# A change to a kernel

A Trainium2 kernel in Tile. Each change is traced through the code before it is run; then its result is given, and at the end why.

## The inputs

From the reference program:

~~~python
kernel_name = 'mk_adj_resnorm_d2_adj_512_c753b2'
def setup_inputs(seed: int = 0):
    np.random.seed(seed)
    _w = jnp.asarray
    def _rec_inputs():
        import jax
        import jax.numpy as jnp
        _gk = jax.random.key(seed)
        x = 7.22e-05 + 1 * jax.random.normal(jax.random.fold_in(_gk, 1), (128, 128, 512), jnp.float32)
        _w = (1.0 + jnp.arange(128, dtype=jnp.float32)) ** -0.5
        _w = _w / _w.mean()
        _pij = jnp.clip(0.03125 * _w[:, None] * _w[None, :], 0.0, 1.0)
        _a = jax.random.uniform(jax.random.fold_in(_gk, 2), (128, 128, 128)) < _pij
        adj = _a.astype(jnp.int32)
        return x, adj
    x, adj = _rec_inputs()
    def _L0_gnn_setup():
        import jax, jax.numpy as jnp
        import numpy as np
        EMBED_DIM = 512
        N_HEADS = 8
        HEAD_DIM = EMBED_DIM // N_HEADS
        NEG_INF = -1000000000.0
        key = jax.random.key(seed)
        ks = jax.random.split(key, 10)
        bs, n_agents = (64, 256)
        inputs = jax.random.normal(ks[0], (bs, n_agents, EMBED_DIM), dtype=jnp.float32)
        adj = jax.random.randint(ks[1], (bs, n_agents, n_agents), 0, 2, dtype=jnp.int32)
        s = 1.0 / np.sqrt(EMBED_DIM)
        Wq = jax.random.normal(ks[2], (EMBED_DIM, EMBED_DIM), dtype=jnp.float32) * s
        Wk = jax.random.normal(ks[3], (EMBED_DIM, EMBED_DIM), dtype=jnp.float32) * s
        Wv = jax.random.normal(ks[4], (EMBED_DIM, EMBED_DIM), dtype=jnp.float32) * s
        Wo = jax.random.normal(ks[5], (EMBED_DIM, EMBED_DIM), dtype=jnp.float32) * s
        bq = jnp.zeros((EMBED_DIM,), jnp.float32)
        bk = jnp.zeros((EMBED_DIM,), jnp.float32)
        bv = jnp.zeros((EMBED_DIM,), jnp.float32)
        bo = jnp.zeros((EMBED_DIM,), jnp.float32)
        return {'inputs': inputs, 'adj': adj, 'Wq': Wq, 'bq': bq, 'Wk': Wk, 'bk': bk, 'Wv': Wv, 'bv': bv, 'Wo': Wo, 'bo': bo}
    _L0_gnn_all = _L0_gnn_setup()
    _L0_gnn_in = {k: v for k, v in _L0_gnn_all.items() if k in ('Wq', 'bq', 'Wk', 'bk', 'Wv', 'bv', 'Wo', 'bo', )}
    del _L0_gnn_all
    def _L1_gnn_setup():
        import jax, jax.numpy as jnp
        import numpy as np
        ALPHA = 0.2
        def _leaky(x):
            return jnp.where(x >= 0, x, ALPHA * x)
        key = jax.random.key(seed)
        k1, k2, k3, k4 = jax.random.split(key, 4)
        B, N, F_in, F_out = (4, 2048, 512, 512)
        h = jax.random.normal(k1, (B, N, F_in), dtype=jnp.float32)
        W = jax.random.normal(k2, (F_in, F_out), dtype=jnp.float32) * 0.05
        a = jax.random.normal(k3, (2 * F_out, 1), dtype=jnp.float32) * 0.05
        adj = jax.random.randint(k4, (B, N, N), 0, 2, dtype=jnp.int32)
        return {'h': h, 'W': W, 'a': a, 'adj': adj}
    _L1_gnn_all = _L1_gnn_setup()
    _L1_gnn_in = {k: v for k, v in _L1_gnn_all.items() if k in ('W', 'a', )}
    del _L1_gnn_all
    return {
        "x": x,
        "adj": adj,
        "L0_gnn_Wq": _L0_gnn_in["Wq"],
        "L0_gnn_bq": _L0_gnn_in["bq"],
        "L0_gnn_Wk": _L0_gnn_in["Wk"],
        "L0_gnn_bk": _L0_gnn_in["bk"],
        "L0_gnn_Wv": _L0_gnn_in["Wv"],
        "L0_gnn_bv": _L0_gnn_in["bv"],
        "L0_gnn_Wo": _L0_gnn_in["Wo"],
        "L0_gnn_bo": _L0_gnn_in["bo"],
        "L1_gnn_W": _L1_gnn_in["W"],
        "L1_gnn_a": _L1_gnn_in["a"],
    }
~~~

## The kernel

This version passes the check below.

~~~python
from contextlib import ExitStack
import concourse.bass as bass
import concourse.tile as tile
from concourse import mybir
from concourse.masks import make_identity
from concourse._compat import with_exitstack
F32 = mybir.dt.float32
BF16 = mybir.dt.bfloat16
I32 = mybir.dt.int32
AF = mybir.ActivationFunctionType
ALU = mybir.AluOpType
AX = mybir.AxisListType
PSUM = bass.MemoryType.PSUM
H = 8
GROUP = 4
EPS = 1e-5
ALPHA = 0.2
BIG = -1e30
@with_exitstack
def kernel_body(
    ctx: ExitStack,
    tc: tile.TileContext,
    x: bass.AP,
    adj: bass.AP,
    Wq: bass.AP,
    bq: bass.AP,
    Wk: bass.AP,
    bk: bass.AP,
    Wv: bass.AP,
    bv: bass.AP,
    Wo: bass.AP,
    bo: bass.AP,
    W1: bass.AP,
    a1: bass.AP,
    out: bass.AP,
):
    nc = tc.nc
    B, P, D = x.shape
    assert P == 128 and B % GROUP == 0 and D == 4 * P
    NC = D // P
    HD = D // H
    HALF = D // 2
    QSCALE = 1.0 / float(HD) ** 0.5
    const = ctx.enter_context(tc.tile_pool(name="const", bufs=1))
    big = ctx.enter_context(tc.tile_pool(name="big", bufs=2))
    work = ctx.enter_context(tc.tile_pool(name="work", bufs=1))
    small = ctx.enter_context(tc.tile_pool(name="small", bufs=3))
    dram = ctx.enter_context(tc.tile_pool(name="dram", bufs=3, space=bass.MemoryType.DRAM))
    ps_mm = ctx.enter_context(tc.tile_pool(name="ps_mm", bufs=5, space=PSUM))
    ps_st = ctx.enter_context(tc.tile_pool(name="ps_st", bufs=1, space=PSUM))
    def psum(name):
        return ps_mm.tile([P, D], F32, name=name, tag="mm")
    ident = const.tile([P, P], F32, name="ident")
    make_identity(nc, ident)
    mhalf = const.tile([P, 1], F32, name="mhalf")
    nc.gpsimd.memset(mhalf, -0.5)
    b_rows = small.tile([2 * NC, P], F32, name="b_rows", tag="e", bufs=1)
    nc.scalar.dma_start(b_rows[:NC, :], bq.rearrange("(c p) -> c p", p=P))
    nc.scalar.dma_start(b_rows[NC:, :], bv.rearrange("(c p) -> c p", p=P))
    b_cols = const.tile([P, 2, NC], F32, name="b_cols")
    p_b = psum("p_b")
    nc.tensor.transpose(p_b[:, : 2 * NC], b_rows, ident[: 2 * NC, : 2 * NC])
    nc.vector.tensor_scalar_mul(b_cols[:, 0, :], p_b[:, :NC], QSCALE)
    nc.vector.tensor_copy(b_cols[:, 1, :], p_b[:, NC : 2 * NC])
    def strassen_weight(w, t, queue, spread_rows=True, scale=None, extend=None):
        width = t[0].shape[-1]
        b12 = work.tile([P, 2, width], F32, name="b12", tag="z")
        blocks = {(0, 0): t[0], (1, 0): t[1], (0, 1): b12, (1, 1): t[2]}
        for (k, o), dst in blocks.items():
            if spread_rows:
                rows = w.rearrange("(q k c i) (o f) -> k o q i c f", q=4, k=2, c=2, o=2)
                for q in range(4):
                    queue.dma_start(dst[32 * q : 32 * q + 32, :, :HALF], rows[k, o, q])
            else:
                rows = w.rearrange("(k c p) (o f) -> k o p c f", k=2, c=2, o=2)
                queue.dma_start(dst[:, :, :HALF], rows[k, o])
            if scale is not None:
                nc.vector.tensor_scalar_mul(dst, dst, scale)
        if extend is not None:
            extend(blocks)
        nc.vector.tensor_sub(t[4], b12, t[0])
        nc.vector.tensor_sub(t[6], t[2], b12)
        nc.vector.tensor_sub(t[5], t[2], t[4])
        nc.vector.tensor_sub(t[3], t[1], t[5])
    wq = const.tile([P, 7, 2, HALF], F32, name="wq")
    wk = const.tile([P, 7, 2, HALF], F32, name="wk")
    wo = const.tile([P, 7, 2, HALF], F32, name="wo")
    w1 = const.tile([P, 7, 2, HALF + 1], F32, name="w1")
    wv = dram.tile([7, P, 2, HALF], F32, name="wv", bufs=1)
    def load_wq():
        strassen_weight(Wq, [wq[:, n] for n in range(7)], nc.scalar, scale=QSCALE)
    def load_wk():
        strassen_weight(Wk, [wk[:, n] for n in range(7)], nc.sync)
    def load_wv():
        tiles = [big.tile([P, 2, 2, HALF], F32, name="wv_t", tag="v", bufs=3) for _ in range(3)]
        tiles.append(work.tile([P, 2, 2, HALF], F32, name="wv_t", tag="paT"))
        t = [tiles[n // 2][:, n % 2] for n in range(7)]
        strassen_weight(Wv, t, nc.sync)
        for n in range(7):
            nc.sync.dma_start(wv[n], t[n])
    def load_wo():
        strassen_weight(Wo, [wo[:, n] for n in range(7)], nc.sync, spread_rows=False)
        bo_b = work.tile([P, D], F32, name="bo_b", tag="y")
        nc.sync.dma_start(bo_b, bo.partition_broadcast(P))
        rows = work.tile([P, NC, P], F32, name="bv_rows", tag="z")
        nc.vector.tensor_copy(rows, b_cols[:, 1, :].unsqueeze(2).to_broadcast([P, NC, P]))
        p = psum("p_bo")
        parts = [(0, 0, 0), (0, 1, 1), (1, 0, 0), (1, 4, 0), (1, 2, 1)]
        for o, n, k in parts:
            for c in range(2):
                nc.tensor.matmul(
                    p[:, o * HALF : (o + 1) * HALF],
                    rows[:, 2 * k + c, :],
                    wo[:, n, c, :],
                    start=o == 0 and n == 0 and c == 0,
                    stop=True,
                    skip_group_check=True,
                )
        nc.vector.tensor_add(bo_b, bo_b, p)
        nc.vector.tensor_sub(bo_b[:, HALF:], bo_b[:, HALF:], bo_b[:, :HALF])
        for n in range(3):
            row = slice(32 * n, 32 * n + 1)
            part = work.tile([P, D], BF16, name="b_part", tag="z")
            nc.vector.tensor_copy(part, bo_b)
            nc.vector.tensor_copy(bias_rows[row, :], part[row, :])
            nc.vector.tensor_sub(bo_b, bo_b, part)
    bias_rows = const.tile([96, D], BF16, name="bias_rows")
    nc.gpsimd.memset(bias_rows, 0.0)
    ones = const.tile([96, P], BF16, name="ones")
    nc.gpsimd.memset(ones, 1.0)
    def load_w1():
        a_b = work.tile([P, 2, D], F32, name="a_b", tag="paz")
        nc.sync.dma_start(
            a_b.rearrange("p s f -> p (s f)"),
            a1.rearrange("f o -> (f o)").partition_broadcast(P),
        )
        def extend(blocks):
            sums = small.tile([P, 2, 2, 2, 2], F32, name="wa", bufs=1)
            for (k, o), block in blocks.items():
                for c in range(2):
                    for s in range(2):
                        scr = work.tile([P, HALF], F32, name="wa_scr", tag="y")
                        nc.vector.scalar_tensor_tensor(
                            scr,
                            block[:, c, :HALF],
                            1.0,
                            a_b[:, s, o * HALF : (o + 1) * HALF],
                            op0=ALU.mult,
                            op1=ALU.mult,
                            accum_out=sums[:, s, k, o, c : c + 1],
                        )
            for (k, o), block in blocks.items():
                for c in range(2):
                    nc.vector.tensor_add(
                        block[:, c, HALF:],
                        sums[:, o, k, 0, c : c + 1],
                        sums[:, o, k, 1, c : c + 1],
                    )
        strassen_weight(W1, [w1[:, n] for n in range(7)], nc.sync, extend=extend)
    X, XT, XS, Q, K, V, MF, PA, OT, X1T, X1, WH, ATT = ({} for _ in range(13))
    def spread(src):
        z = work.tile([P, 4, P], F32, name="xz", bufs=3)
        block = src.rearrange("(a i) (q e) -> q i a e", i=32, q=4)
        for q in range(4):
            nc.sync.dma_start(z[32 * q : 32 * q + 32], block[q])
        return z
    def transpose_blocks(dst, z):
        nc.vector.transpose(
            dst.rearrange("p c (a i) -> p a c i", i=32),
            z.rearrange("p a (c i) -> p a c i", i=32),
        )
    def load_x(b):
        X[b] = spread(x[b])
    def load_residual(b):
        X1[b] = work.tile([P, D], F32, name="x1", bufs=7)
        nc.sync.dma_start(X1[b], x[b])
    def transpose_x(b):
        g, j = divmod(b, GROUP)
        if j == 0:
            XT[g] = big.tile([P, NC, GROUP * P], F32, name="xT")
        transpose_blocks(XT[g][:, :, j * P : (j + 1) * P], X.pop(b))
        if j == GROUP - 1:
            sums = big.tile([P, 3, 2, 2 * P], F32, name="xS")
            XS[g] = left_blocks(XT[g], sums)
    def left_blocks(xT, sums):
        xt = xT.rearrange("p (i c) (h t) -> p i h c t", i=2, h=2)
        a11, a12, a21, a22 = (xt[:, i, h] for h in range(2) for i in range(2))
        nc.gpsimd.tensor_add(sums[:, 0], a21, a22)
        nc.gpsimd.tensor_sub(sums[:, 1], sums[:, 0], a11)
        nc.gpsimd.tensor_sub(sums[:, 2], a11, a21)
        nc.gpsimd.tensor_sub(a21, a12, sums[:, 1])
        return (a11, a12, a21, a22, sums[:, 0], sums[:, 1], sums[:, 2])
    def strassen(bank, multiply, read, add):
        p, t = {}, {}
        def p1():
            p["y"] = bank("y")
            multiply(p["y"], 0, True)
            t[0] = read("t0", p["y"], 0)
        def p5():
            p["w"] = bank("w")
            multiply(p["w"], 4, True)
        def p6():
            multiply(p["y"], 5, False)
            t[2] = read("t2", p["y"], 1)
        def p2():
            p["x"] = bank("x")
            multiply(p["x"], 1, True)
            add(0, 0, p["x"], t[0])
        def p7():
            multiply(p["y"], 6, False)
            t[3] = read("t3", p["y"], 1)
            add(1, 1, p["w"], t[3])
        def p4():
            multiply(p["y"], 3, False)
            add(1, 0, p["y"], None)
        def p3():
            multiply(p["w"], 2, False)
            add(0, 1, p["w"], t[2])
        return [p1, p5, p6, p2, p7, p4, p3]
    def copy_out(dst, p, o, bias):
        if bias is None:
            nc.scalar.copy(dst, p)
            return
        for m in range(2):
            col = bias[:, 2 * o + m : 2 * o + m + 1]
            nc.scalar.activation(dst[:, m, :], p[:, m, :], AF.Identity, bias=col)
    def group_product(g, turn, weight, out, transposed_out, bias=None):
        def bank(role):
            tag = "abc"[("ywx".index(role) - turn) % 3]
            return ps_st.tile([P, 2, 2 * P], F32, name=f"st_{role}", tag=tag)
        def multiply(p, n, start):
            w, xs = weight(n), XS[g][n]
            for m in range(2):
                cols = slice(m * P, (m + 1) * P)
                for kc in range(2):
                    lhs, rhs = xs[:, kc, cols], w[:, kc, :]
                    if transposed_out:
                        lhs, rhs = w[:, kc, cols], xs[:, kc, :]
                    nc.tensor.matmul(
                        p[:, m, :],
                        lhs,
                        rhs,
                        start=start and m == 0 and kc == 0,
                        stop=True,
                        skip_group_check=True,
                    )
        def read(name, p, o):
            t = work.tile([P, 2, 2 * P], F32, name=f"st_{name}")
            copy_out(t, p, o, bias)
            return t
        def add(h, o, p, t):
            if t is None:
                copy_out(out(h, o), p, o, bias)
            else:
                nc.vector.tensor_add(out(h, o), p, t)
        return strassen(bank, multiply, read, add)
    def products(g):
        for h in range(2):
            Q[g, h] = big.tile([P, NC, HALF], F32, name="qT", bufs=4)
            K[g, h] = big.tile([P, NC, HALF], F32, name="kT", bufs=3)
            V[g, h] = big.tile([P, 2, D], F32, name="v", bufs=3)
        def features_first(dst):
            return lambda h, o: dst[g, h][:, 2 * o : 2 * o + 2, :]
        def tokens_first(dst):
            return lambda h, o: dst[g, h][:, :, o * HALF : (o + 1) * HALF]
        ring, todo = {}, [0, 4, 5, 1, 6, 3, 2]
        def fetch():
            if todo:
                n = todo.pop(0)
                ring[n] = work.tile([P, 2, HALF], F32, name="wv_n", bufs=3)
                nc.sync.dma_start(ring[n], wv[n])
        def fetched(n):
            fetch()
            return ring.pop(n)
        chains = [
            group_product(g, 3 * g, lambda n: wq[:, n], features_first(Q), True, b_cols[:, 0, :]),
            group_product(g, 3 * g + 1, lambda n: wk[:, n], features_first(K), True),
            group_product(g, 3 * g + 2, fetched, tokens_first(V), False),
        ]
        fetch_first = chains[1][3]
        def with_fetch():
            fetch_first()
            fetch()
            fetch()
        chains[1][3] = with_fetch
        order = chains[0][:5]
        for n in range(3):
            if n < 2:
                order.append(chains[n + 1][0])
            order += chains[n][5:]
            if n < 2:
                order += chains[n + 1][1:5]
        return order
    def pair_product(xs, w, add, bias=None):
        width = w.shape[-1]
        def multiply(p, n, start):
            if start and bias is not None and n in (0, 4):
                cols = slice(0, HALF) if n == 0 else slice(HALF, D)
                nc.tensor.matmul(
                    p[:, :width], ones, bias[:, cols], start=True, stop=True, skip_group_check=True
                )
                start = False
            for kc in range(2):
                nc.tensor.matmul(
                    p[:, :width],
                    xs[n][:, kc, :],
                    w[:, n, kc, :],
                    start=start and kc == 0,
                    stop=True,
                    skip_group_check=True,
                )
        def read_out(name, p, o):
            t = work.tile([P, HALF + 1], F32, name=f"pr_{name}")
            nc.scalar.copy(t[:, :width], p[:, :width])
            return t[:, :width]
        return strassen(
            lambda role: psum(f"p_{role}"),
            multiply,
            read_out,
            lambda h, o, p, t: add(h, o, p[:, :width], t),
        )
    def mask(b):
        a = small.tile([P, P], I32, name="adj", bufs=2)
        nc.sync.dma_start(a, adj[b])
        MF[b] = small.tile([P, P], F32, name="mf", bufs=9)
        nc.scalar.copy(MF[b], a)
        nc.vector.tensor_scalar(MF[b], MF[b], 0.0, BIG, ALU.is_le, ALU.mult)
    def scores(b):
        q, k = (a[b // GROUP, b % GROUP // 2] for a in (Q, K))
        cols = slice(b % 2 * P, (b % 2 + 1) * P)
        lg = [psum(f"lg{r}").rearrange("p (c k) -> p c k", c=NC) for r in range(2)]
        for c in range(NC):
            for r in range(2):
                rows = slice(r * HD, (r + 1) * HD)
                nc.tensor.matmul(
                    lg[r][:, c, :], q[rows, c, cols], k[rows, c, cols], start=True, stop=True
                )
        pa = work.tile([P, 4, H, 32], F32, name="pa")
        by_head = pa.rearrange("p b h k -> p h b k")
        for r in range(2):
            nc.vector.tensor_add(
                by_head[:, r * NC : (r + 1) * NC],
                lg[r].rearrange("p c (b k) -> p c b k", b=4),
                MF[b].rearrange("p (b k) -> p b k", b=4).unsqueeze(1).to_broadcast([P, NC, 4, 32]),
            )
        nmax = small.tile([P, H], F32, name="nmax")
        nc.vector.tensor_reduce(nmax, by_head, AX.XY, ALU.max, negate=True)
        sums = small.tile([P, H], F32, name="sums")
        rs = small.tile([P, H], F32, name="rs")
        for half in range(2):
            heads = slice(half * NC, (half + 1) * NC)
            for h in range(half * NC, (half + 1) * NC):
                nc.scalar.activation(
                    pa[:, :, h, :],
                    pa[:, :, h, :],
                    AF.Exp,
                    bias=nmax[:, h : h + 1],
                    accum_out=sums[:, h : h + 1],
                )
            nc.vector.reciprocal(rs[:, heads], sums[:, heads])
        for h in range(H):
            nc.scalar.activation(
                pa[:, :, h, :], pa[:, :, h, :], AF.Copy, scale=rs[:, h : h + 1]
            )
        PA[b] = pa
    def spread_pa(b):
        d = dram.tile([P, 4, H * 32], F32, name="pa_dram")
        nc.sync.dma_start(d, PA[b].rearrange("p b h k -> p b (h k)"))
        PA[b] = work.tile([P, 4, H * 32], F32, name="paz")
        block = d.rearrange("(a i) b e -> b i a e", i=32)
        for k in range(4):
            nc.sync.dma_start(PA[b][32 * k : 32 * k + 32], block[k])
    def attend(b):
        paT = work.tile([P, H, P], F32, name="paT")
        nc.vector.transpose(
            paT.rearrange("p h (a i) -> p a h i", i=32),
            PA.pop(b).rearrange("p a (h k) -> p a h k", k=32),
        )
        v = V[b // GROUP, b % GROUP // 2][:, b % 2, :]
        p = psum("p_oT").rearrange("p (c q) -> p c q", c=NC)
        def run():
            for c in range(NC):
                for r in range(2):
                    h = 2 * c + r
                    nc.tensor.matmul(
                        p[r * HD : (r + 1) * HD, c, :],
                        v[:, h * HD : (h + 1) * HD],
                        paT[:, r * NC + c, :],
                        start=True,
                        stop=True,
                    )
            pair, h = divmod(b, 2)
            if h == 0:
                OT[pair] = work.tile([P, NC, 2 * P], F32, name="oT")
            nc.scalar.copy(OT[pair][:, :, h * P : (h + 1) * P], p)
            if h == 1:
                sums = work.tile([P, 3, 2, P], F32, name="oS")
                OT[pair] = left_blocks(OT[pair], sums)
        return run
    def layernorm(dst, src):
        st = small.tile([P, 6], F32, name="st")
        nc.vector.bn_stats(st, src)
        mv = small.tile([P, 2], F32, name="mv")
        nc.vector.bn_aggr(mv, st)
        ve = small.tile([P, 1], F32, name="ve")
        nc.gpsimd.tensor_scalar_add(ve, mv[:, 1:2], EPS)
        rstd = small.tile([P, 1], F32, name="rstd")
        nc.gpsimd.tensor_tensor(rstd, ve, mhalf, ALU.pow)
        nc.vector.tensor_scalar(dst, src, mv[:, 0:1], rstd, ALU.subtract, ALU.mult)
    def project_o(pair):
        y = {}
        def residual(b, o, src):
            dst = X1[b][:, o * HALF : (o + 1) * HALF] if o is not None else X1[b]
            nc.vector.scalar_tensor_tensor(dst, src, 0.0, dst, op0=ALU.max, op1=ALU.add)
        def done(b):
            layernorm(X1[b], X1[b])
            d = dram.tile([P, D], F32, name="x1_dram")
            nc.sync.dma_start(d, X1[b])
            X[b, 1] = spread(d)
        def add(h, o, p, t):
            b = 2 * pair + h
            if h == 0:
                if o == 0:
                    y[0] = work.tile([P, D], F32, name="y")
                nc.vector.tensor_add(y[0][:, o * HALF : (o + 1) * HALF], p, t)
                if o == 1:
                    residual(b, None, y[0])
                    done(b)
            elif o == 1:
                nc.vector.tensor_add(t, p, t)
                residual(b, 1, t)
            else:
                residual(b, 0, p)
                done(b)
        return pair_product(OT.pop(pair), wo, add, bias_rows)
    def transpose_x1(b):
        pair, h = divmod(b, 2)
        if h == 0:
            X1T[pair] = work.tile([P, NC, 2 * P], F32, name="x1T")
        transpose_blocks(X1T[pair][:, :, h * P : (h + 1) * P], X.pop((b, 1)))
        if h == 1:
            sums = work.tile([P, 3, 2, P], F32, name="x1S")
            X1T[pair] = left_blocks(X1T[pair], sums)
    def project_w(pair):
        for h in range(2):
            WH[2 * pair + h] = work.tile([P, 2, HALF + 1], F32, name="wh", bufs=4)
        def add(h, o, p, t):
            dst = WH[2 * pair + h][:, o, :]
            if t is None:
                nc.scalar.copy(dst, p)
            else:
                nc.vector.tensor_add(dst, p, t)
        return pair_product(X1T.pop(pair), w1, add)
    def edge_softmax(b):
        s = WH[b][:, :, HALF : HALF + 1]
        p = psum("p_e").rearrange("p (c k) -> p c k", c=NC)
        nc.tensor.transpose(p[:, 0, :], s[:, 0, :].to_broadcast([P, P]), ident)
        nc.tensor.transpose(p[:, 1, :], MF.pop(b), ident)
        e = small.tile([P, P], F32, name="e", bufs=1)
        nc.scalar.activation(e, p[:, 0, :], AF.Identity, bias=s[:, 1, :])
        nc.vector.scalar_tensor_tensor(e, e, ALPHA, e, op0=ALU.mult, op1=ALU.max)
        att = small.tile([P, P], F32, name="att", bufs=2)
        nc.vector.tensor_add(att, p[:, 1, :], e)
        nmax = small.tile([P, 1], F32, name="nmax1")
        nc.vector.tensor_reduce(nmax, att, AX.X, ALU.max, negate=True)
        total = small.tile([P, 1], F32, name="total")
        nc.scalar.activation(att, att, AF.Exp, bias=nmax, accum_out=total)
        rt = small.tile([P, 1], F32, name="rt")
        nc.vector.reciprocal(rt, total)
        nc.vector.tensor_scalar(att, att, rt, None, ALU.mult)
        ATT[b] = att
    def finish(b):
        p = psum("p_h")
        wh = WH.pop(b)[:, :, :HALF]
        nc.tensor.matmul(
            p.rearrange("p (o f) -> p o f", o=2), ATT.pop(b), wh, start=True, stop=True
        )
        z = work.tile([P, D], F32, name="z")
        nc.scalar.copy(z, p)
        nc.vector.scalar_tensor_tensor(z, z, ALPHA, z, op0=ALU.mult, op1=ALU.max)
        nc.vector.tensor_add(z, z, X1.pop(b))
        layernorm(z, z)
        nc.sync.dma_start(out[b], z)
    def on(b):
        return 0 <= b < B
    loads = {-10: load_wq, -6: load_wk, -4: load_wv, 0: load_wo, 2: load_w1}
    group_steps = []
    for t in range(-10, B + 8):
        if t % GROUP == 0 and on(t + 4):
            group_steps = products((t + 4) // GROUP)
        pair_steps = []
        if t % 2 == 1 and on(t - 3):
            pair_steps = project_o((t - 3) // 2)
        if t % 2 == 0 and on(t - 6):
            pair_steps = project_w((t - 6) // 2)
        def group(n):
            for _ in range(min(n, len(group_steps))):
                group_steps.pop(0)()
        def pair(n):
            for _ in range(min(n, len(pair_steps))):
                pair_steps.pop(0)()
        if on(t + 10):
            load_x(t + 10)
        if on(t - 2):
            load_residual(t - 2)
        if on(t + 1):
            mask(t + 1)
        if t in loads:
            loads[t]()
        if on(t):
            scores(t)
        group(1)
        if on(t - 7):
            edge_softmax(t - 7)
        pair(2)
        group(1)
        pair(2)
        group(1)
        pair(1)
        if on(t - 1):
            attend(t - 1)()
        group(1)
        pair(2)
        if on(t - 4):
            transpose_x1(t - 4)
        if on(t):
            spread_pa(t)
        group(21 if t % GROUP == GROUP - 1 else 1)
        if on(t - 7):
            finish(t - 7)
        if on(t + 9):
            transpose_x(t + 9)
_INS = [
    "x",
    "adj",
    "L0_gnn_Wq",
    "L0_gnn_bq",
    "L0_gnn_Wk",
    "L0_gnn_bk",
    "L0_gnn_Wv",
    "L0_gnn_bv",
    "L0_gnn_Wo",
    "L0_gnn_bo",
    "L1_gnn_W",
    "L1_gnn_a",
]
def kernel(**inputs):
    import numpy as _np
    import concourse.bacc as _bacc
    from concourse.bass_utils import run_bass_kernel_spmd as _run
    nc = _bacc.Bacc("TRN2", target_bir_lowering=False, num_devices=1)
    arrays, args = {}, []
    for name in _INS:
        a = _np.ascontiguousarray(inputs[name])
        arrays[f"in_{name}_dram"] = a
        args.append(
            nc.dram_tensor(
                f"in_{name}_dram", a.shape, mybir.dt.from_np(a.dtype), kind="ExternalInput"
            ).ap()
        )
    shape = tuple(inputs["x"].shape)
    args.append(nc.dram_tensor("out_0_dram", shape, F32, kind="ExternalOutput").ap())
    with tile.TileContext(nc) as tc:
        kernel_body(tc, *args)
    r = _run(nc, [arrays], core_ids=[0])
    return r.results[0]["out_0_dram"]
~~~

## The check

Each version is built for the chip and then run in the instruction-level simulator with its race detector on. The run must end, and the outputs must be finite and agree with the reference within bounds. A version can fail by a data race, a semaphore race, a deadlock, NaN or inf, wrong values, a read of memory that it has not written, or a refusal by the build. The simulator fills memory that was never written with NaN and refuses most reads of bytes that still belong to an earlier tile. Tile gives a tile its slot at its first write; tiles of one tag take their slots in the order in which the code first writes them, while other ready work may be reordered; a deadlock over slots is found when the kernel is built.

## Change 1, to the kernel above

~~~diff
--- before.py
+++ after.py
@@ -62,9 +62,8 @@
     nc.tensor.transpose(p_b[:, : 2 * NC], b_rows, ident[: 2 * NC, : 2 * NC])
     nc.vector.tensor_scalar_mul(b_cols[:, 0, :], p_b[:, :NC], QSCALE)
     nc.vector.tensor_copy(b_cols[:, 1, :], p_b[:, NC : 2 * NC])
-    def strassen_weight(w, t, queue, spread_rows=True, scale=None, extend=None):
-        width = t[0].shape[-1]
-        b12 = work.tile([P, 2, width], F32, name="b12", tag="z")
+    def weight_blocks(w, t, queue, spread_rows=True):
+        b12 = work.tile([P, 2, t[0].shape[-1]], F32, name="b12", tag="z")
         blocks = {(0, 0): t[0], (1, 0): t[1], (0, 1): b12, (1, 1): t[2]}
         for (k, o), dst in blocks.items():
             if spread_rows:
@@ -74,10 +73,8 @@
             else:
                 rows = w.rearrange("(k c p) (o f) -> k o p c f", k=2, c=2, o=2)
                 queue.dma_start(dst[:, :, :HALF], rows[k, o])
-            if scale is not None:
-                nc.vector.tensor_scalar_mul(dst, dst, scale)
-        if extend is not None:
-            extend(blocks)
+        return blocks
+    def right_blocks(t, b12):
         nc.vector.tensor_sub(t[4], b12, t[0])
         nc.vector.tensor_sub(t[6], t[2], b12)
         nc.vector.tensor_sub(t[5], t[2], t[4])
@@ -88,53 +85,70 @@
     w1 = const.tile([P, 7, 2, HALF + 1], F32, name="w1")
     wv = dram.tile([7, P, 2, HALF], F32, name="wv", bufs=1)
     def load_wq():
-        strassen_weight(Wq, [wq[:, n] for n in range(7)], nc.scalar, scale=QSCALE)
+        t = [wq[:, n] for n in range(7)]
+        blocks = weight_blocks(Wq, t, nc.scalar)
+        def combine():
+            for dst in blocks.values():
+                nc.vector.tensor_scalar_mul(dst, dst, QSCALE)
+            right_blocks(t, blocks[0, 1])
+        return combine
     def load_wk():
-        strassen_weight(Wk, [wk[:, n] for n in range(7)], nc.sync)
+        t = [wk[:, n] for n in range(7)]
+        blocks = weight_blocks(Wk, t, nc.sync)
+        return lambda: right_blocks(t, blocks[0, 1])
     def load_wv():
         tiles = [big.tile([P, 2, 2, HALF], F32, name="wv_t", tag="v", bufs=3) for _ in range(3)]
         tiles.append(work.tile([P, 2, 2, HALF], F32, name="wv_t", tag="paT"))
         t = [tiles[n // 2][:, n % 2] for n in range(7)]
-        strassen_weight(Wv, t, nc.sync)
-        for n in range(7):
-            nc.sync.dma_start(wv[n], t[n])
+        blocks = weight_blocks(Wv, t, nc.sync)
+        def combine():
+            right_blocks(t, blocks[0, 1])
+            for n in range(7):
+                nc.sync.dma_start(wv[n], t[n])
+        return combine
     def load_wo():
-        strassen_weight(Wo, [wo[:, n] for n in range(7)], nc.sync, spread_rows=False)
+        t = [wo[:, n] for n in range(7)]
+        blocks = weight_blocks(Wo, t, nc.sync, spread_rows=False)
         bo_b = work.tile([P, D], F32, name="bo_b", tag="y")
         nc.sync.dma_start(bo_b, bo.partition_broadcast(P))
-        rows = work.tile([P, NC, P], F32, name="bv_rows", tag="z")
-        nc.vector.tensor_copy(rows, b_cols[:, 1, :].unsqueeze(2).to_broadcast([P, NC, P]))
-        p = psum("p_bo")
-        parts = [(0, 0, 0), (0, 1, 1), (1, 0, 0), (1, 4, 0), (1, 2, 1)]
-        for o, n, k in parts:
-            for c in range(2):
-                nc.tensor.matmul(
-                    p[:, o * HALF : (o + 1) * HALF],
-                    rows[:, 2 * k + c, :],
-                    wo[:, n, c, :],
-                    start=o == 0 and n == 0 and c == 0,
-                    stop=True,
-                    skip_group_check=True,
-                )
-        nc.vector.tensor_add(bo_b, bo_b, p)
-        nc.vector.tensor_sub(bo_b[:, HALF:], bo_b[:, HALF:], bo_b[:, :HALF])
-        for n in range(3):
-            row = slice(32 * n, 32 * n + 1)
-            part = work.tile([P, D], BF16, name="b_part", tag="z")
-            nc.vector.tensor_copy(part, bo_b)
-            nc.vector.tensor_copy(bias_rows[row, :], part[row, :])
-            nc.vector.tensor_sub(bo_b, bo_b, part)
+        def combine():
+            right_blocks(t, blocks[0, 1])
+            rows = work.tile([P, NC, P], F32, name="bv_rows", tag="z")
+            nc.vector.tensor_copy(rows, b_cols[:, 1, :].unsqueeze(2).to_broadcast([P, NC, P]))
+            p = psum("p_bo")
+            parts = [(0, 0, 0), (0, 1, 1), (1, 0, 0), (1, 4, 0), (1, 2, 1)]
+            for o, n, k in parts:
+                for c in range(2):
+                    nc.tensor.matmul(
+                        p[:, o * HALF : (o + 1) * HALF],
+                        rows[:, 2 * k + c, :],
+                        wo[:, n, c, :],
+                        start=o == 0 and n == 0 and c == 0,
+                        stop=True,
+                        skip_group_check=True,
+                    )
+            nc.vector.tensor_add(bo_b, bo_b, p)
+            nc.vector.tensor_sub(bo_b[:, HALF:], bo_b[:, HALF:], bo_b[:, :HALF])
+            for n in range(3):
+                row = slice(32 * n, 32 * n + 1)
+                part = work.tile([P, D], BF16, name="b_part", tag="z")
+                nc.vector.tensor_copy(part, bo_b)
+                nc.vector.tensor_copy(bias_rows[row, :], part[row, :])
+                nc.vector.tensor_sub(bo_b, bo_b, part)
+        return combine
     bias_rows = const.tile([96, D], BF16, name="bias_rows")
     nc.gpsimd.memset(bias_rows, 0.0)
     ones = const.tile([96, P], BF16, name="ones")
     nc.gpsimd.memset(ones, 1.0)
     def load_w1():
-        a_b = work.tile([P, 2, D], F32, name="a_b", tag="paz")
+        t = [w1[:, n] for n in range(7)]
+        blocks = weight_blocks(W1, t, nc.sync)
+        a_b = work.tile([P, 2, D], F32, name="a_b", tag="x1T")
         nc.sync.dma_start(
             a_b.rearrange("p s f -> p (s f)"),
             a1.rearrange("f o -> (f o)").partition_broadcast(P),
         )
-        def extend(blocks):
+        def combine():
             sums = small.tile([P, 2, 2, 2, 2], F32, name="wa", bufs=1)
             for (k, o), block in blocks.items():
                 for c in range(2):
@@ -156,7 +170,8 @@
                         sums[:, o, k, 0, c : c + 1],
                         sums[:, o, k, 1, c : c + 1],
                     )
-        strassen_weight(W1, [w1[:, n] for n in range(7)], nc.sync, extend=extend)
+            right_blocks(t, blocks[0, 1])
+        return combine
     X, XT, XS, Q, K, V, MF, PA, OT, X1T, X1, WH, ATT = ({} for _ in range(13))
     def spread(src):
         z = work.tile([P, 4, P], F32, name="xz", bufs=3)
@@ -319,104 +334,116 @@
             read_out,
             lambda h, o, p, t: add(h, o, p[:, :width], t),
         )
-    def mask(b):
-        a = small.tile([P, P], I32, name="adj", bufs=2)
-        nc.sync.dma_start(a, adj[b])
+    def load_mask(b):
+        MF[b] = small.tile([P, P], I32, name="adj", bufs=2)
+        nc.sync.dma_start(MF[b], adj[b])
+    def mask_float(b):
+        a = MF[b]
         MF[b] = small.tile([P, P], F32, name="mf", bufs=9)
         nc.scalar.copy(MF[b], a)
+    def mask(b):
         nc.vector.tensor_scalar(MF[b], MF[b], 0.0, BIG, ALU.is_le, ALU.mult)
-    def scores(b):
-        q, k = (a[b // GROUP, b % GROUP // 2] for a in (Q, K))
-        cols = slice(b % 2 * P, (b % 2 + 1) * P)
-        lg = [psum(f"lg{r}").rearrange("p (c k) -> p c k", c=NC) for r in range(2)]
+    class Softmax:
+        def __init__(self, b):
+            self.b = b
+            q, k = (a[b // GROUP, b % GROUP // 2] for a in (Q, K))
+            cols = slice(b % 2 * P, (b % 2 + 1) * P)
+            self.lg = [psum(f"lg{r}").rearrange("p (c k) -> p c k", c=NC) for r in range(2)]
+            for c in range(NC):
+                for r in range(2):
+                    rows = slice(r * HD, (r + 1) * HD)
+                    nc.tensor.matmul(
+                        self.lg[r][:, c, :], q[rows, c, cols], k[rows, c, cols], start=True, stop=True
+                    )
+        def maxima(self):
+            self.pa = work.tile([P, 4, H, 32], F32, name="pa")
+            by_head = self.pa.rearrange("p b h k -> p h b k")
+            mf = MF[self.b].rearrange("p (b k) -> p b k", b=4)
+            for r in range(2):
+                nc.vector.tensor_add(
+                    by_head[:, r * NC : (r + 1) * NC],
+                    self.lg[r].rearrange("p c (b k) -> p c b k", b=4),
+                    mf.unsqueeze(1).to_broadcast([P, NC, 4, 32]),
+                )
+            self.nmax = small.tile([P, H], F32, name="nmax")
+            nc.vector.tensor_reduce(self.nmax, by_head, AX.XY, ALU.max, negate=True)
+            self.sums = small.tile([P, H], F32, name="sums")
+            self.rs = small.tile([P, H], F32, name="rs")
+        def exp(self, *heads):
+            for h in heads:
+                nc.scalar.activation(
+                    self.pa[:, :, h, :],
+                    self.pa[:, :, h, :],
+                    AF.Exp,
+                    bias=self.nmax[:, h : h + 1],
+                    accum_out=self.sums[:, h : h + 1],
+                )
+        def reciprocals(self, half):
+            heads = slice(half * NC, (half + 1) * NC)
+            nc.vector.reciprocal(self.rs[:, heads], self.sums[:, heads])
+        def divide(self, *heads):
+            for h in heads:
+                nc.scalar.activation(
+                    self.pa[:, :, h, :], self.pa[:, :, h, :], AF.Copy, scale=self.rs[:, h : h + 1]
+                )
+        def spread(self):
+            d = dram.tile([P, 4, H * 32], F32, name="pa_dram")
+            nc.sync.dma_start(d, self.pa.rearrange("p b h k -> p b (h k)"))
+            self.paz = work.tile([P, 4, H * 32], F32, name="paz")
+            block = d.rearrange("(a i) b e -> b i a e", i=32)
+            for k in range(4):
+                nc.sync.dma_start(self.paz[32 * k : 32 * k + 32], block[k])
+        def transpose(self):
+            self.paT = work.tile([P, H, P], F32, name="paT")
+            nc.vector.transpose(
+                self.paT.rearrange("p h (a i) -> p a h i", i=32),
+                self.paz.rearrange("p a (h k) -> p a h k", k=32),
+            )
+    def attend(sm):
+        b = sm.b
+        v = V[b // GROUP, b % GROUP // 2][:, b % 2, :]
+        p = psum("p_oT").rearrange("p (c q) -> p c q", c=NC)
         for c in range(NC):
             for r in range(2):
-                rows = slice(r * HD, (r + 1) * HD)
+                h = 2 * c + r
                 nc.tensor.matmul(
-                    lg[r][:, c, :], q[rows, c, cols], k[rows, c, cols], start=True, stop=True
+                    p[r * HD : (r + 1) * HD, c, :],
+                    v[:, h * HD : (h + 1) * HD],
+                    sm.paT[:, r * NC + c, :],
+                    start=True,
+                    stop=True,
                 )
-        pa = work.tile([P, 4, H, 32], F32, name="pa")
-        by_head = pa.rearrange("p b h k -> p h b k")
-        for r in range(2):
-            nc.vector.tensor_add(
-                by_head[:, r * NC : (r + 1) * NC],
-                lg[r].rearrange("p c (b k) -> p c b k", b=4),
-                MF[b].rearrange("p (b k) -> p b k", b=4).unsqueeze(1).to_broadcast([P, NC, 4, 32]),
-            )
-        nmax = small.tile([P, H], F32, name="nmax")
-        nc.vector.tensor_reduce(nmax, by_head, AX.XY, ALU.max, negate=True)
-        sums = small.tile([P, H], F32, name="sums")
-        rs = small.tile([P, H], F32, name="rs")
-        for half in range(2):
-            heads = slice(half * NC, (half + 1) * NC)
-            for h in range(half * NC, (half + 1) * NC):
-                nc.scalar.activation(
-                    pa[:, :, h, :],
-                    pa[:, :, h, :],
-                    AF.Exp,
-                    bias=nmax[:, h : h + 1],
-                    accum_out=sums[:, h : h + 1],
-                )
-            nc.vector.reciprocal(rs[:, heads], sums[:, heads])
-        for h in range(H):
-            nc.scalar.activation(
-                pa[:, :, h, :], pa[:, :, h, :], AF.Copy, scale=rs[:, h : h + 1]
-            )
-        PA[b] = pa
-    def spread_pa(b):
-        d = dram.tile([P, 4, H * 32], F32, name="pa_dram")
-        nc.sync.dma_start(d, PA[b].rearrange("p b h k -> p b (h k)"))
-        PA[b] = work.tile([P, 4, H * 32], F32, name="paz")
-        block = d.rearrange("(a i) b e -> b i a e", i=32)
-        for k in range(4):
-            nc.sync.dma_start(PA[b][32 * k : 32 * k + 32], block[k])
-    def attend(b):
-        paT = work.tile([P, H, P], F32, name="paT")
-        nc.vector.transpose(
-            paT.rearrange("p h (a i) -> p a h i", i=32),
-            PA.pop(b).rearrange("p a (h k) -> p a h k", k=32),
-        )
-        v = V[b // GROUP, b % GROUP // 2][:, b % 2, :]
-        p = psum("p_oT").rearrange("p (c q) -> p c q", c=NC)
-        def run():
-            for c in range(NC):
-                for r in range(2):
-                    h = 2 * c + r
-                    nc.tensor.matmul(
-                        p[r * HD : (r + 1) * HD, c, :],
-                        v[:, h * HD : (h + 1) * HD],
-                        paT[:, r * NC + c, :],
-                        start=True,
-                        stop=True,
-                    )
-            pair, h = divmod(b, 2)
-            if h == 0:
-                OT[pair] = work.tile([P, NC, 2 * P], F32, name="oT")
-            nc.scalar.copy(OT[pair][:, :, h * P : (h + 1) * P], p)
-            if h == 1:
-                sums = work.tile([P, 3, 2, P], F32, name="oS")
-                OT[pair] = left_blocks(OT[pair], sums)
-        return run
-    def layernorm(dst, src):
+        pair, h = divmod(b, 2)
+        if h == 0:
+            OT[pair] = work.tile([P, NC, 2 * P], F32, name="oT")
+        nc.scalar.copy(OT[pair][:, :, h * P : (h + 1) * P], p)
+        if h == 1:
+            sums = work.tile([P, 3, 2, P], F32, name="oS")
+            OT[pair] = left_blocks(OT[pair], sums)
+    def norm_stats(src):
         st = small.tile([P, 6], F32, name="st")
         nc.vector.bn_stats(st, src)
         mv = small.tile([P, 2], F32, name="mv")
         nc.vector.bn_aggr(mv, st)
-        ve = small.tile([P, 1], F32, name="ve")
-        nc.gpsimd.tensor_scalar_add(ve, mv[:, 1:2], EPS)
-        rstd = small.tile([P, 1], F32, name="rstd")
-        nc.gpsimd.tensor_tensor(rstd, ve, mhalf, ALU.pow)
-        nc.vector.tensor_scalar(dst, src, mv[:, 0:1], rstd, ALU.subtract, ALU.mult)
+        with tc.high_priority(offset=400):
+            ve = small.tile([P, 1], F32, name="ve")
+            nc.gpsimd.tensor_scalar_add(ve, mv[:, 1:2], EPS)
+            rstd = small.tile([P, 1], F32, name="rstd")
+            nc.gpsimd.tensor_tensor(rstd, ve, mhalf, ALU.pow)
+        return mv[:, 0:1], rstd
+    def normalize(dst, stats):
+        nc.vector.tensor_scalar(dst, dst, stats[0], stats[1], ALU.subtract, ALU.mult)
     def project_o(pair):
         y = {}
         def residual(b, o, src):
             dst = X1[b][:, o * HALF : (o + 1) * HALF] if o is not None else X1[b]
             nc.vector.scalar_tensor_tensor(dst, src, 0.0, dst, op0=ALU.max, op1=ALU.add)
-        def done(b):
-            layernorm(X1[b], X1[b])
+        def store(b, stats):
+            normalize(X1[b], stats)
             d = dram.tile([P, D], F32, name="x1_dram")
             nc.sync.dma_start(d, X1[b])
             X[b, 1] = spread(d)
+        stats = {}
         def add(h, o, p, t):
             b = 2 * pair + h
             if h == 0:
@@ -425,13 +452,15 @@
                 nc.vector.tensor_add(y[0][:, o * HALF : (o + 1) * HALF], p, t)
                 if o == 1:
                     residual(b, None, y[0])
-                    done(b)
+                    stats[0] = norm_stats(X1[b])
+                    store(b + 1, stats[1])
+                    later.append(lambda: store(b, stats[0]))
             elif o == 1:
                 nc.vector.tensor_add(t, p, t)
                 residual(b, 1, t)
             else:
                 residual(b, 0, p)
-                done(b)
+                stats[1] = norm_stats(X1[b])
         return pair_product(OT.pop(pair), wo, add, bias_rows)
     def transpose_x1(b):
         pair, h = divmod(b, 2)
@@ -451,85 +480,149 @@
             else:
                 nc.vector.tensor_add(dst, p, t)
         return pair_product(X1T.pop(pair), w1, add)
-    def edge_softmax(b):
-        s = WH[b][:, :, HALF : HALF + 1]
-        p = psum("p_e").rearrange("p (c k) -> p c k", c=NC)
-        nc.tensor.transpose(p[:, 0, :], s[:, 0, :].to_broadcast([P, P]), ident)
-        nc.tensor.transpose(p[:, 1, :], MF.pop(b), ident)
-        e = small.tile([P, P], F32, name="e", bufs=1)
-        nc.scalar.activation(e, p[:, 0, :], AF.Identity, bias=s[:, 1, :])
-        nc.vector.scalar_tensor_tensor(e, e, ALPHA, e, op0=ALU.mult, op1=ALU.max)
-        att = small.tile([P, P], F32, name="att", bufs=2)
-        nc.vector.tensor_add(att, p[:, 1, :], e)
-        nmax = small.tile([P, 1], F32, name="nmax1")
-        nc.vector.tensor_reduce(nmax, att, AX.X, ALU.max, negate=True)
-        total = small.tile([P, 1], F32, name="total")
-        nc.scalar.activation(att, att, AF.Exp, bias=nmax, accum_out=total)
-        rt = small.tile([P, 1], F32, name="rt")
-        nc.vector.reciprocal(rt, total)
-        nc.vector.tensor_scalar(att, att, rt, None, ALU.mult)
-        ATT[b] = att
-    def finish(b):
-        p = psum("p_h")
-        wh = WH.pop(b)[:, :, :HALF]
-        nc.tensor.matmul(
-            p.rearrange("p (o f) -> p o f", o=2), ATT.pop(b), wh, start=True, stop=True
-        )
-        z = work.tile([P, D], F32, name="z")
-        nc.scalar.copy(z, p)
-        nc.vector.scalar_tensor_tensor(z, z, ALPHA, z, op0=ALU.mult, op1=ALU.max)
-        nc.vector.tensor_add(z, z, X1.pop(b))
-        layernorm(z, z)
-        nc.sync.dma_start(out[b], z)
+    class EdgeSoftmax:
+        def __init__(self, b):
+            self.b = b
+            s = WH[b][:, :, HALF : HALF + 1]
+            self.p = psum("p_e").rearrange("p (c k) -> p c k", c=NC)
+            nc.tensor.transpose(self.p[:, 0, :], s[:, 0, :].to_broadcast([P, P]), ident)
+            nc.tensor.transpose(self.p[:, 1, :], MF.pop(b), ident)
+            self.e = small.tile([P, P], F32, name="e", bufs=1)
+            nc.scalar.activation(self.e, self.p[:, 0, :], AF.Identity, bias=s[:, 1, :])
+        def maxima(self):
+            e = self.e
+            nc.vector.scalar_tensor_tensor(e, e, ALPHA, e, op0=ALU.mult, op1=ALU.max)
+            self.att = small.tile([P, P], F32, name="att", bufs=2)
+            nc.vector.tensor_add(self.att, self.p[:, 1, :], e)
+            self.nmax = small.tile([P, 1], F32, name="nmax1")
+            nc.vector.tensor_reduce(self.nmax, self.att, AX.X, ALU.max, negate=True)
+        def exp(self):
+            self.total = small.tile([P, 1], F32, name="total")
+            nc.scalar.activation(self.att, self.att, AF.Exp, bias=self.nmax, accum_out=self.total)
+        def divide(self):
+            rt = small.tile([P, 1], F32, name="rt")
+            nc.vector.reciprocal(rt, self.total)
+            nc.vector.tensor_scalar(self.att, self.att, rt, None, ALU.mult)
+    class Finish:
+        def __init__(self, edge):
+            self.b = edge.b
+            p = psum("p_h")
+            wh = WH.pop(self.b)[:, :, :HALF]
+            nc.tensor.matmul(
+                p.rearrange("p (o f) -> p o f", o=2), edge.att, wh, start=True, stop=True
+            )
+            self.z = work.tile([P, D], F32, name="z")
+            nc.scalar.copy(self.z, p)
+        def residual(self):
+            z = self.z
+            nc.vector.scalar_tensor_tensor(z, z, ALPHA, z, op0=ALU.mult, op1=ALU.max)
+            nc.vector.tensor_add(z, z, X1.pop(self.b))
+        def stats(self):
+            self.st = norm_stats(self.z)
+        def store(self):
+            normalize(self.z, self.st)
+            nc.sync.dma_start(out[self.b], self.z)
     def on(b):
         return 0 <= b < B
-    loads = {-10: load_wq, -6: load_wk, -4: load_wv, 0: load_wo, 2: load_w1}
+    engines = {mybir.EngineType.PE, mybir.EngineType.DVE, mybir.EngineType.Activation}
+    ctx.enter_context(tc.manual_schedule(engines=engines))
+    class Nothing:
+        def __getattr__(self, name):
+            return lambda *args: None
+    none = Nothing()
+    combine = {}
     group_steps = []
-    for t in range(-10, B + 8):
+    later = []
+    sm = fin = none
+    load_x(0)
+    load_x(1)
+    combine["wq"] = load_wq()
+    load_x(2)
+    load_x(3)
+    transpose_x(0)
+    transpose_x(1)
+    combine["wq"]()
+    combine["wk"] = load_wk()
+    transpose_x(2)
+    transpose_x(3)
+    load_x(4)
+    combine["wk"]()
+    combine["wv"] = load_wv()
+    for t in range(-4, B + 9):
+        pair_steps = []
         if t % GROUP == 0 and on(t + 4):
             group_steps = products((t + 4) // GROUP)
-        pair_steps = []
         if t % 2 == 1 and on(t - 3):
             pair_steps = project_o((t - 3) // 2)
         if t % 2 == 0 and on(t - 6):
             pair_steps = project_w((t - 6) // 2)
-        def group(n):
+        def group(n=1):
             for _ in range(min(n, len(group_steps))):
                 group_steps.pop(0)()
-        def pair(n):
+        def pair(n=1):
             for _ in range(min(n, len(pair_steps))):
                 pair_steps.pop(0)()
-        if on(t + 10):
-            load_x(t + 10)
+        if on(t + 9):
+            load_x(t + 9)
         if on(t - 2):
             load_residual(t - 2)
         if on(t + 1):
+            load_mask(t + 1)
+        if t == 0:
+            combine["wo"] = load_wo()
+        if t == 2:
+            combine["w1"] = load_w1()
+        last, sm = sm, Softmax(t) if on(t) else none
+        while later:
+            later.pop(0)()
+        sm.maxima()
+        group()
+        edge = EdgeSoftmax(t - 7) if on(t - 7) else none
+        fin.residual()
+        edge.maxima()
+        fin.stats()
+        pair()
+        sm.exp(0, 1, 2, 3)
+        edge.exp()
+        pair()
+        sm.exp(4, 5)
+        last.transpose()
+        group()
+        sm.reciprocals(0)
+        sm.exp(6, 7)
+        fin.store()
+        pair()
+        edge.divide()
+        pair()
+        sm.reciprocals(1)
+        sm.divide(0, 1, 2, 3)
+        group()
+        sm.divide(4, 5)
+        pair()
+        sm.divide(6, 7)
+        if on(t + 1):
+            mask_float(t + 1)
+        if last is not none:
+            attend(last)
+        sm.spread()
+        group()
+        if on(t + 8):
+            transpose_x(t + 8)
+        if on(t + 1):
             mask(t + 1)
-        if t in loads:
-            loads[t]()
-        if on(t):
-            scores(t)
-        group(1)
-        if on(t - 7):
-            edge_softmax(t - 7)
+        if t % 2 == 0:
+            for b in (t - 4, t - 3):
+                if on(b):
+                    transpose_x1(b)
+        if t == -4:
+            combine["wv"]()
+        if t == 1:
+            combine["wo"]()
+        if t == 3:
+            combine["w1"]()
         pair(2)
-        group(1)
-        pair(2)
-        group(1)
-        pair(1)
-        if on(t - 1):
-            attend(t - 1)()
-        group(1)
-        pair(2)
-        if on(t - 4):
-            transpose_x1(t - 4)
-        if on(t):
-            spread_pa(t)
         group(21 if t % GROUP == GROUP - 1 else 1)
-        if on(t - 7):
-            finish(t - 7)
-        if on(t + 9):
-            transpose_x(t + 9)
+        fin = Finish(edge) if edge is not none else none
 _INS = [
     "x",
     "adj",
~~~

### Trace

**1. Hunks in diff order.**
- `strassen_weight` is split into `weight_blocks` (loads; `b12`, work tag "z") and `right_blocks` (four DVE subtractions).
- `load_wq`, `load_wk`, `load_wv`, `load_wo` and `load_w1` return a `combine` closure. Tags: "z", "v", "paT", "y" (`bo_b`, `wa_scr`). `a_b` moves from "paz" to "x1T".
- The mask is split in three: "adj" (2 slots), "mf" (9 slots).
- `Softmax` splits `scores`, with `pa`, `paz`, `paT`, `nmax`, `sums`, `rs` and PSUM tag "mm" (5 slots).
- `norm_stats` and `normalize` split `layernorm`; `project_o` stores b+1 first and b through `later`.
- `EdgeSoftmax` and `Finish` use `e`, `att`, "mm" and `z`.
- `manual_schedule` names PE, DVE and Activation. There is a new prologue, the loop runs from -4 to B+8, and the steps are interleaved.

**2. What the schedule fixes.** The definition of `tc.manual_schedule(engines=engines)` is not printed. Its use names PE, DVE and Activation, and the body has been rearranged statement by statement, so each of the three issues in code order. A slot must then be released by something that does not sit behind the waiting write on its own engine. The Trainium skill describes VectorE as a strict FIFO. Every one-slot tag therefore has to be walked in code order.

**3. Tag "z", one slot.** Does a `b12` overlap another tile? `combine["wq"]()` precedes `load_wk()`, and `combine["wk"]()` precedes `load_wv()`. The wv `b12` ends at t=-4. The wo `b12` lives from t=0 to t=1, and `bv_rows` and the three `b_part` tiles follow `right_blocks` in that closure. The w1 `b12` lives from t=2 to t=3. The first `Finish` comes at t=7. The key `blocks[0, 1]` is `b12`. No overlap.

**4. wv and the "v" slots.** `combine["wv"]()` runs at t=-4. Five group steps run per t, so `with_fetch` is step 10, the first step of t=-2; the stores to `wv` precede it in code. V is first written at step 17, at t=-1, when the three `wv_t` tiles are finished. For a middle group, V[g+1,0] is written at t=4g+3 beside live V[g,1], and V[g,0] ended with `attend` at t=4g+2. Three slots suffice.

**5. K, XT and the Strassen banks.** K[g+1,1] is first written at step 11, t=4g+2, and K[g,0] was last read by `Softmax(4g+1)`. Closed. XT[k+2] starts at t=4k, and XT[k] finished under `group(21)` at t=4k-1. The rotation by `turn` gives the next chain's y the old x bank, read at step p2; the remaining banks follow likewise.

**6. PSUM tag "mm", five slots.** `lg0` and `lg1` are read by `sm.maxima()` before `p_e` is written. `p_e` is read by `edge.maxima()` before the pair banks open. y, w, x and `p_oT` make four at most. `p_h` is copied at once, and `p_bo` at t=1 meets no pair product. Closed.

**7. `a_b` under "x1T".** Its load is at t=2 and its last read at t=3; `transpose_x1` first runs at t=4. Sizes agree, 1024 fp32 each. At t=6 the transposes of b=2 and 3 precede `pair(2)`, whose p4 and p3 still read x1T[0]. Does that close a cycle? The waiting write is on DVE and the reads are on PE. p4 needs only an ACT read of bank y, and p3 needs the add of `add(1, 1, ...)`, which is ahead of the transposes on DVE. PE can proceed, so this is a delay and not a cycle.

**8. Tag "y", one slot (`work` has bufs=1).** Its users are `bo_b` (`tag="y"`), `wa_scr` (`tag="y"`) and `y[0] = work.tile([P, D], F32, name="y")`. `bo_b` runs from t=0 to `combine["wo"]()` at t=1, before any `project_o`. That one closes.

`wa_scr` is written inside `combine["w1"]()`, at t=3. What else happens at t=3? `if t % 2 == 1 and on(t - 3)` holds with t-3=0, so `pair_steps = project_o(0)`, seven steps: p1, p5, p6, p2, p7, p4, p3.
- The single `pair()` calls come after `fin.stats()`, `edge.exp()`, `fin.store()`, `edge.divide()` and `sm.divide(4, 5)`: five in all, so p1, p5, p6, p2, p7.
- The fourth is p2: `add(0, 0, p["x"], t[0])`. In `project_o`, h=0 and o=0 create `y[0]`, and `nc.vector.tensor_add(y[0][:, 0:256], p, t)` writes it. It now holds the only "y" slot.
- Next comes `if t == 3: combine["w1"]()`. Its first DVE instruction is the `scalar_tensor_tensor` writing `scr`, tag "y", which needs that slot.
- Only afterwards comes `pair(2)`: p4, then p3 with `add(0, 1, ...)`. That writes `y[0][:, 256:512]` and then runs `residual(b, None, y[0])`, both on `nc.vector`.

So the `wa_scr` write waits for the release of `y[0]`, and the release waits for two DVE instructions behind it in DVE's fixed order.

**9. Can the cycle be avoided?** Could `wa_scr` be placed before `y[0]`? No: tiles of one tag are first written in code order, and `y[0]` is earlier. Could DVE run p3's add early? Not with DVE in `engines`. Could the tags differ? `y[0]` has no explicit tag and takes the default from its name; the explicit `tag="y"` on the two weight scratch tiles points to that slot. In the earlier code `load_w1` ran at t=2, and all of an odd t's `project_o` steps ran without a "y" user between them. Moving `combine` to t=3 places it between p7 and p4.

**10. Remaining places.** "mf" holds at most eight live tiles. "x1" holds b=t-8 to t-2, seven in seven slots. `wh` holds three of four. `stats[1]` is set in p4 before `store(b + 1, stats[1])` in p3. `later` is drained after the next `Softmax`, before `transpose_x1` reads `X[b, 1]`. Operands keep their engines, and the GpSimd operations touch SBUF only.

**11. Weighing.** The slot cycle on "y" at t=3 holds under every schedule that keeps DVE's code order, and it would be met while slots are assigned, before simulation. No earlier fault was found. The forecast is a deadlock over slots reported by the build, with the residual doubt on the unprinted `manual_schedule`.

Verdict before the run: it deadlocks (chance of passing: 4 in 100).

### Result

The version deadlocked.

~~~text
DeadlockException: Deadlock detected!
Tile x1_1785 (needed by I-1786, InstDMACopy from kernel.py::191) is waiting for a slot of tag 'x1' (without tag= or offset=, a tile's tag is its name) of pool 'work' (bufs=7); all of that tag's slots are held by x1_1100, x1_1255, x1_1406, x1_1604, x1_628, x1_755, x1_977.
Tile adj_1257 (needed by I-1258, InstDMACopy from kernel.py::339) is waiting for a slot of tag 'adj' (without tag= or offset=, a tile's tag is its name) of pool 'small' (bufs=2); all of that tag's slots are held by adj_1102, adj_979.
Tile wa_scr_881 (needed by I-882, InstTensorScalarPtr from kernel.py::157) is waiting for a slot of tag 'y' of pool 'work' (bufs=1); all of that tag's slots are held by y_819.
Tile wv_n_1428 (needed by I-1429, InstDMACopy from kernel.py::286) is waiting for a slot of tag 'wv_n' (without tag= or offset=, a tile's tag is its name) of pool 'work' (bufs=3); all of that tag's slots are held by wv_n_1290, wv_n_1292, wv_n_1334.
If the tiles on a line above must be live at the same time, raise bufs= for their tag or give some of them another tag.
  line 656, in kernel: with tile.TileContext(nc) as tc:
~~~

## Trying a fix

Step 8 found this fault. The message's `wa_scr_881`, a DVE write from `combine["w1"]()`, waits for the single `work` slot of tag `y`, held by `y_819`, which is `y[0]`. The repair must put the last use of `y[0]`, in p3, ahead of that write.

~~~diff
--- before.py
+++ after.py
@@ -619,7 +619,7 @@
         if t == 1:
             combine["wo"]()
+        pair(2)
         if t == 3:
             combine["w1"]()
-        pair(2)
         group(21 if t % GROUP == GROUP - 1 else 1)
         fin = Finish(edge) if edge is not none else none
~~~

At t=3 `pair(2)` now issues p4 and p3, so `residual(b, None, y[0])` ends `y[0]` before `wa_scr` is written. The w1 `b12` still ends before the first `z` of t=7, `a_b` before x1T at t=4, and `w1` is complete before `project_w` at t=6. No tile grows. The x1, adj and wv_n lines look like consequences of the stalled DVE. A second cycle hidden behind this one, or a race, remains the doubt. Chance of passing: 87 in 100.

The patched version passed the check.

The run confirms the cause and the patch; it was not run on a chip. The patch cures the fault: the w1 scratch writes follow the last use of `y[0]`. It gives up having them between p7 and p4. "The repair must put the last use of `y[0]`, in p3, ahead of that write" is too strict: a separate tag for `wa_scr` would also break this cycle, at the cost of SBUF space. Calling `combine["w1"]()` before p2 at t=3 would also break this cycle, since the scratch tiles would then end before `y[0]` is first written.

## Why change 1 failed

The deciding rule is that a one-slot tag frees only after its tile's last use, so a write that needs the slot cannot stand ahead of that use on one engine in fixed order. It comes from the slot rule stated with the check and the code's order. The old kernel ran `load_w1` at t=2, an iteration without `project_o` steps, so no tile of that tag was half-used.

On a chip. The build stops while the instructions are being ordered, so no program exists and nothing reaches a chip.

The trace in hindsight. The forecast was right, and steps 8 and 9 decided it.

Step 4 is false at "`with_fetch` is step 10": five, one, two, then p5, p6 and p2 of the K chain make it step 11, still the first of t=-2. Step 4 is also false at "V is first written at step 17": p2 of the V chain is step 18, still t=-1. Step 5 is false at "K[g+1,1] is first written at step 11": that is K[g+1,0]; K[g+1,1] comes with p7, step 12, still t=4g+2.

Step 2 inferred the meaning of the unprinted `manual_schedule`; the deadlock, and the pass after one reordering, agree with it.

To carry over. When setup work is moved into a hand-ordered engine stream, list its scratch tags and check that each has a slot that can come free there. A slot cannot come free if the remaining uses of its tile stand behind the new write, on the same engine or on another engine that waits for it. With one slot, a single half-used tile whose remaining uses stand behind the new write in this way is enough to close the cycle.
